# A change to a kernel

A Trainium2 kernel in Tile for eight cores. Each change is traced through the code before it is run; then its result is given, and at the end why.

## The inputs

From the reference program:

~~~python
kernel_name = 'mk_conv_preact_d1_conv_nchw768_r2_e411df'
_drawn_inputs = setup_float32
def setup_float32(seed: int=0):
    np.random.seed(seed)
    _w = jnp.asarray
    def _rec_inputs():
        import jax
        import jax.numpy as jnp
        _gk = jax.random.key(0)
        x = -0.0002221 + 1 * jax.random.normal(jax.random.fold_in(_gk, 1), (32, 384, 32, 32), jnp.float32)
        return x
    x = _rec_inputs()
    def _L0_conv_setup():
        import jax, jax.numpy as jnp
        import numpy as np
        DIM = 384
        HEADS = 12
        B, C, H, W = (32, DIM, 32, 32)
        key = jax.random.key(0)
        k1, k2, k3, k4 = jax.random.split(key, 4)
        x = jax.random.normal(k1, (B, C, H, W), dtype=jnp.float32)
        scale = 1.0 / np.sqrt(DIM)
        qkv_w = jax.random.normal(k2, (DIM, DIM), dtype=jnp.float32) * scale
        temp = jnp.ones((HEADS, 1), dtype=jnp.float32)
        out_w = jax.random.normal(k3, (DIM, DIM), dtype=jnp.float32) * scale
        out_b = jax.random.normal(k4, (DIM,), dtype=jnp.float32) * 0.01
        return {'x': x, 'qkv_w': qkv_w, 'temp': temp, 'out_w': out_w, 'out_b': out_b}
    _L0_conv_all = _L0_conv_setup()
    _L0_conv_in = {k: v for k, v in _L0_conv_all.items() if k in ('qkv_w', 'temp', 'out_w', 'out_b')}
    del _L0_conv_all
    return {'x': x, 'L0_conv_qkv_w': _L0_conv_in['qkv_w'], 'L0_conv_temp': _L0_conv_in['temp'], 'L0_conv_out_w': _L0_conv_in['out_w'], 'L0_conv_out_b': _L0_conv_in['out_b']}
def setup_float32(seed=0):
    import zlib
    import numpy as np
    out = dict(_drawn_inputs(seed))
    spreads = {'L0_conv_temp': (1.0, 0.6)}
    factors = {'L0_conv_out_b': 6.263}
    for name, (base, spread) in spreads.items():
        noise = np.random.default_rng([zlib.crc32(name.encode()), seed]).standard_normal(out[name].shape)
        drawn = base * np.exp(spread * noise) if base else spread * noise
        out[name] = jnp.asarray(drawn.astype(out[name].dtype))
    for name, factor in factors.items():
        out[name] = (out[name] * factor).astype(out[name].dtype)
    return out
def setup_inputs():
    return {k: jnp.asarray(v).astype(jnp.bfloat16) for k, v in setup_float32(0).items()}
~~~

## The kernel

This version passes the check below.

~~~python
from contextlib import ExitStack
from concourse import mybir
from concourse.libnrt import PhysicalAddress, get_dma_mask_from_physical, logical_to_physical_core_id
BF = mybir.dt.bfloat16
F32 = mybir.dt.float32
I32 = mybir.dt.int32
ET = mybir.EngineType
ALU = mybir.AluOpType
ACTF = mybir.ActivationFunctionType
AX = mybir.AxisListType
NB = 4
NLAND = 2
NWARM = 4
NPRE = 2
SEM = {}
FREE = 0
PIECES = [[(0, 1), (1, 3)], [(0, 2), (2, 3)]]
SEM = {}
FREE = 0
def pieces(b, u, s):
    if u:
        return [(0, 2), (2, 3)] if b + 1 < NB else [(0, 3)]
    return [(0, 1), (1, 3)] if s == 0 or b + 1 < NB else [(0, 3)]
def sender(s, u, k0):
    if (u, k0) == (1, 2):
        return min(s, 1)
    return min(s, 2) if (u, k0) == (0, 0) else s
for _b in range(NB):
    for _s in range(7):
        for _u in range(2):
            for _k, _ in PIECES[_u]:
                _g = sender(_s, _u, _k)
                if _g < _s:
                    SEM[_b, _s, _u, _k] = SEM[_b, _g, _u, _k]
                elif _b >= NLAND:
                    SEM[_b, _s, _u, _k] = SEM[_b - NLAND, _s, _u, _k]
                else:
                    SEM[_b, _s, _u, _k] = FREE
                    FREE += 1
def input_shard_spec():
    return {"x": (("core_a", "core_b", "hbm"), None, None, None)}
def _route(src, dst, node):
    return PhysicalAddress.from_phys(dst, node_id=node), get_dma_mask_from_physical(src, dst)
def kernel(tc, ins, outs):
    nc = tc.nc
    V, A, T, P = nc.vector, nc.scalar, nc.tensor, nc.gpsimd
    out = outs[0]
    o4 = out.rearrange("b (p k) (u v) w -> b u p k (v w)", k=3, u=2)
    x = ins["x"].rearrange("b (p k) h w -> b p k (h w)", k=3)
    with ExitStack() as es:
        cp = es.enter_context(tc.sbuf_pool(name="const", bufs=1))
        sb = es.enter_context(tc.sbuf_pool(name="sb", bufs=2))
        s1 = es.enter_context(tc.sbuf_pool(name="s1", bufs=1))
        ps = es.enter_context(tc.psum_pool(name="ps", bufs=1))
        def big(tag="e"):
            return ps.tile([128, 512], F32, tag=tag, name=tag, bufs=3)
        def small(shape, dt):
            return ps.tile(shape, dt, tag="sm", name="sm", bufs=2)
        xt = [cp.tile([128, 3, 1024], BF, name=f"x{b}") for b in range(NB)]
        land = [[cp.tile([128, 2, 1536], BF, name=f"land{r}_{s}") for s in range(7)] for r in range(NLAND)]
        qn = cp.tile([128, 3, 384], BF, name="qn")
        on = cp.tile([128, 3, 384], BF, name="on")
        tb = cp.tile([128, 12], BF, name="tb")
        bb = cp.tile([128, 3], BF, name="bb")
        for k in range(3):
            for u in range(2):
                nc.sync.dma_start(out=xt[0][:, k, u * 512:u * 512 + 512], in_=x[0, :, k, u * 512:u * 512 + 512])
        nc.sync.dma_start(out=qn[:], in_=ins["L0_conv_qkv_w"].rearrange("(j p) c -> p j c", p=128))
        nc.sync.dma_start(out=on[:], in_=ins["L0_conv_out_w"].rearrange("(p k) c -> p k c", k=3))
        nc.sync.dma_start(out=tb[:], in_=ins["L0_conv_temp"].rearrange("h o -> (h o)").partition_broadcast(128))
        nc.sync.dma_start(out=bb[:], in_=ins["L0_conv_out_b"].rearrange("(p k) -> p k", k=3))
        for b in range(1, NB):
            nc.sync.dma_start(out=xt[b][:], in_=x[b])
        ident = cp.tile([128, 128], BF, name="ident")
        G = cp.tile([128, 128], F32, name="G")
        G32 = cp.tile([128, 32], BF, name="G32")
        nth = cp.tile([128, 1], F32, name="nth")
        Ga = cp.tile([128, 128], F32, name="Ga")
        msk = cp.tile([128, 3, 12], F32, name="msk")
        msk2 = cp.tile([128, 2, 12], F32, name="msk2")
        E = cp.tile([128, 384], BF, name="E")
        ones = cp.tile([128, 128], BF, name="ones")
        wrm = cp.tile([128, 512], BF, name="wrm")
        eps5 = cp.tile([128, 2], F32, name="eps5")
        eps8 = cp.tile([128, 24], F32, name="eps8")
        zero = cp.tile([1, 128], BF, name="zero")
        mhalf = cp.tile([128, 1], F32, name="mhalf")
        scr = cp.tile([128, 1], F32, name="scr")
        piTs = [cp.tile([128, 1024], BF, name=f"piT{i}") for i in range(2)]
        V.memset(wrm[:].bitcast(F32), 0.5)
        V.memset(scr[:], 1.0)
        V.memset(eps5[:, 0:1], 0.0)
        V.memset(eps5[:, 1:2], 1e-5)
        V.memset(eps8[:], 1e-8)
        V.memset(mhalf[:], -0.5)
        V.memset(nth[:], 1.0 / 12288.0)
        V.memset(ones[:], 1.0)
        V.memset(zero[:], 0.0)
        for t in piTs:
            V.memset(t[:].bitcast(F32), 0.0)
        def band(t, pattern, mult, width):
            P.affine_select(out=t, in_=t, compare_op=ALU.is_ge, fill=0.0, base=0, pattern=pattern, channel_multiplier=mult)
            P.affine_select(out=t, in_=t, compare_op=ALU.is_ge, fill=0.0, base=width - 1,
                            pattern=[[-s, n] for s, n in pattern], channel_multiplier=-mult)
        P.memset(G32[:], 1.0)
        band(G32[:], [[-4, 32]], 1, 4)
        P.memset(ident[:], 1.0)
        band(ident[:], [[-1, 128]], 1, 1)
        P.memset(G[:], 0.25)
        band(G[:].rearrange("p (g f) -> p g f", f=4), [[-4, 32], [0, 4]], 1, 4)
        P.tensor_scalar(out=Ga[:], in0=G[:], scalar1=1.0 / 3072.0, scalar2=None, op0=ALU.mult)
        P.memset(msk[:], 1.0)
        band(msk[:], [[128, 3], [-32, 12]], 1, 32)
        def late_consts():
            P.memset(msk2[:], 1.0)
            band(msk2[:].rearrange("p a (j h) -> p (a j) h", h=4), [[0, 6], [-32, 4]], 1, 32)
            P.memset(E[:], 1.0)
            band(E[:], [[1, 384]], -32, 32)
        bias = cp.tile([128, 3], F32, name="bias")
        maskt = cp.tile([128, 3, 12], F32, name="maskt")
        w1T = cp.tile([128, 3, 384], BF, name="w1T")
        w2T = cp.tile([128, 3, 3, 128], BF, name="w2T")
        cc = es.enter_context(tc.collective(replica_groups=[list(range(8))],
                                            shared_outs=[t[:] for lr in land for t in lr],
                                            sems=FREE + NB - NLAND))
        def warm(n, width=512):
            if n:
                pd = big()
                for _ in range(n):
                    T.matmul(pd[:, :width], lhsT=wrm[:, :128], rhs=wrm[:, :width], start=True, stop=True)
        def bn(b, st, pieces, lo, hi):
            for n in range(lo, hi):
                k, a, e = pieces[n]
                V.bn_stats(out=st[:, n], in_=xt[b][:, k, a:e])
        FULL = [(k, u * 512, u * 512 + 512) for k in range(3) for u in range(2)]
        def fold(b, st, pg):
            mv = sb.tile([128, 2], F32, name="mv")
            nm = sb.tile([128, 1], F32, name="nm")
            ve = sb.tile([128, 1], F32, name="ve")
            rs = sb.tile([128, 1], F32, name="rs")
            mh = sb.tile([128, 2], BF, name="mh")
            gs = sb.tile([128, 2], F32, name="gs")
            wp = sb.tile([128, 3, 384], BF, name="wp")
            def aggr():
                V.bn_aggr(out=mv[:], in_=st[:])
            def ex2():
                V.scalar_tensor_tensor(out=mv[:, 1:2], in0=mv[:, 0:1], scalar=mv[:, 0:1], in1=mv[:, 1:2],
                                       op0=ALU.mult, op1=ALU.add)
            def group():
                T.matmul(pg[:], lhsT=G[:], rhs=eps5[:], start=True, stop=False)
                T.matmul(pg[:], lhsT=G[:], rhs=mv[:], start=False, stop=True)
            def evac():
                V.tensor_scalar(out=nm[:], in0=pg[:, 0:1], scalar1=pg[:, 0:1], scalar2=-1.0, op0=ALU.mult, op1=ALU.mult)
            def msq():
                V.tensor_copy(gs[:], pg[:])
            def var():
                V.tensor_scalar(out=ve[:], in0=nm[:], scalar1=(gs if b == 1 else pg)[:, 1:2], scalar2=1e-5, op0=ALU.add, op1=ALU.max)
                P.tensor_tensor(out=rs[:], in0=ve[:], in1=mhalf[:], op=ALU.pow)
            def mhi():
                V.tensor_copy(mh[:, 0:1], gs[:, 0:1])
            def mlo():
                V.tensor_tensor(out=mh[:, 1:2], in0=gs[:, 0:1], in1=mh[:, 0:1], op=ALU.subtract)
            def scale():
                for k in range(3):
                    (P if b == 1 else V).tensor_scalar(out=wp[:, k], in0=w1T[:, k], scalar1=rs[:], scalar2=None, op0=ALU.mult)
            return (wp, mh), [aggr, ex2, group, evac, msq, var, mhi, mlo, scale]
        def stats0():
            xb = xt[0]
            pg = small([128, 2], F32)
            px = small([128, 32], F32)
            late_consts()
            sa = sb.tile([128, 6], F32, name="sa")
            se2 = sb.tile([128, 1], F32, name="se2")
            S4 = sb.tile([128, 32, 4], F32, name="S4")
            ja = s1.tile([128, 512], BF, name="ja")
            jv = s1.tile([128, 512], BF, name="jv")
            for n, (k, a, e) in enumerate(FULL):
                for t in range(a, e, 128):
                    T.matmul(px[:], lhsT=xb[:, k, t:t + 128], rhs=G32[:], start=(n == 0 and t == a), stop=(n == 5 and t + 128 == e))
                if n < 5:
                    warm(1, 256)
                if n % 2:
                    A.activation(out=ja[:], in_=xb[:, k, a:e], func=ACTF.Square, accum_out=sa[:, n:n + 1])
                else:
                    V.scalar_tensor_tensor(out=jv[:], in0=xb[:, k, a:e], scalar=1.0, in1=xb[:, k, a:e], op0=ALU.mult,
                                           op1=ALU.mult, accum_out=sa[:, n:n + 1])
            V.tensor_copy(S4[:], px[:].unsqueeze(2).to_broadcast([128, 32, 4]))
            T.matmul(pg[:], lhsT=G[:], rhs=eps5[:], start=True, stop=False)
            V.tensor_reduce(out=se2[:], in_=sa[:], axis=AX.X, op=ALU.add)
            def w1tr(k):
                pt = big("em"[k % 2])[:].bitcast(BF)
                for j in range(3):
                    T.transpose(pt[:, j * 128:(j + 1) * 128], qn[:, j, k:384:3], ident[:])
                A.copy(w1T[:, k], pt[:, :384])
            T.matmul(pg[:, 0:1], lhsT=S4[:].rearrange("p g f -> p (g f)"), rhs=nth[:], start=False, stop=False)
            T.matmul(pg[:, 1:2], lhsT=Ga[:], rhs=se2[:], start=False, stop=True)
            w1tr(0)
            w1tr(1)
            w1tr(2)
            res, steps = fold(0, None, pg)
            for f in steps[3:]:
                f()
            V.tensor_copy(bias[:], bb[:])
            V.tensor_copy(maskt[:, 0], tb[:])
            for j in (2, 1, 0):
                V.tensor_tensor(out=maskt[:, j], in0=msk[:, j], in1=maskt[:, 0], op=ALU.mult)
            for j in range(3):
                pt = big("em"[j % 2])[:].bitcast(BF)
                for k in range(3):
                    T.transpose(pt[:, k * 128:(k + 1) * 128], on[:, k, j * 128:(j + 1) * 128], ident[:])
                A.mul(w2T[:, j].rearrange("p k m -> p (k m)"), pt[:, :384], -1.0)
            warm(NPRE)
            return res
        def sample(b, wp, mh, fill, more):
            xb = xt[b]
            if more:
                st1 = sb.tile([128, 6, 6], F32, name="st")
            nbn = iter(range(6))
            def stat(n=1):
                for _ in range(n if more else 0):
                    i = next(nbn)
                    bn(b + 1, st1, FULL, i, i + 1)
            w = sb.tile([128, 3, 1024], BF, name="w")
            wq = sb.tile([128, 3, 1024], BF, name="wq")
            wqT = sb.tile([128, 3, 8, 128], BF, name="wqT")
            nrm = sb.tile([128, 3, 2], F32, name="nrm")
            inv = sb.tile([128, 3], F32, name="inv")
            Bm = sb.tile([128, 3, 12], BF, name="Bm")
            nb = sb.tile([128, 3], F32, name="nb")
            pws, pts = {}, {}
            half = [slice(0, 512), slice(512, 1024)]
            def mm(j, u, ks=(0, 1, 2)):
                if 0 in ks:
                    pws[j, u] = big("em"[u])
                pw = pws[j, u]
                for k in ks:
                    T.matmul(pw[:], lhsT=wp[:, k, j * 128:(j + 1) * 128], rhs=xb[:, k, half[u]], start=(k == 0), stop=(k == 2))
            def sq(j, u):
                A.activation(out=wq[:, j, half[u]], in_=pws[j, u][:], func=ACTF.Square, bias=nb[:, j:j + 1],
                             accum_out=nrm[:, j, u:u + 1])
            def cpw(j, u, eng):
                if eng is not A:
                    eng.tensor_scalar(out=w[:, j, half[u]], in0=pws[j, u][:], scalar1=nb[:, j:j + 1], scalar2=None, op0=ALU.add)
                else:
                    A.activation(out=w[:, j, half[u]], in_=pws[j, u][:], func=ACTF.Identity, bias=nb[:, j:j + 1])
            def nadd(js):
                V.tensor_tensor(out=inv[:, js], in0=nrm[:, js, 0], in1=nrm[:, js, 1], op=ALU.add)
            def nmax(js):
                V.tensor_scalar(out=inv[:, js], in0=inv[:, js], scalar1=1e-24, scalar2=None, op0=ALU.max)
            def nboth(j):
                V.tensor_scalar(out=inv[:, j:j + 1], in0=nrm[:, j, 0:1], scalar1=nrm[:, j, 1:2], scalar2=1e-24,
                                op0=ALU.add, op1=ALU.max)
            def nrec(js):
                V.reciprocal(inv[:, js], inv[:, js])
            def nmask(js):
                n = js.stop - js.start
                V.tensor_tensor(out=Bm[:, js], in0=maskt[:, js], in1=inv[:, js].unsqueeze(2).to_broadcast([128, n, 12]),
                                op=ALU.mult)
            def tr(j):
                pt = pts[j] = big("eme"[j])[:].bitcast(BF)
                for t in range(8):
                    T.transpose(pt[:, t * 128:(t + 1) * 128], wq[:, j, t * 128:(t + 1) * 128], ident[:])
            def trc(j, eng, lo=0, hi=1024):
                o = wqT[:, j].rearrange("p t m -> p (t m)")[:, lo:hi]
                if eng is A:
                    A.copy(o, pts[j][:, lo:hi])
                else:
                    V.tensor_copy(o, pts[j][:, lo:hi])
            mm(0, 0, (0, 1))
            pb = small([128, 3, 2], F32)
            for j in range(3):
                for k in range(3):
                    T.matmul(pb[:, j], lhsT=wp[:, k, j * 128:(j + 1) * 128], rhs=mh[:], start=(k == 0), stop=(k == 2))
            mm(0, 0, (2,))
            V.tensor_reduce(out=nb[:], in_=pb[:], axis=AX.X, op=ALU.add, negate=True)
            for j, u in ((0, 1), (1, 0), (1, 1), (2, 0), (2, 1)):
                mm(j, u)
            for j in range(3):
                for u in range(2):
                    sq(j, u)
            js01, js2 = slice(0, 2), slice(2, 3)
            pss = small([128, 8, 12], F32)
            res = steps = None
            def step(i):
                if more:
                    steps[i]()
            if b:
                stat(2)
                cpw(0, 0, V)
                stat()
                cpw(0, 1, V)
                cpw(1, 0, V)
            else:
                res, steps = fold(1, st1, small([128, 2], F32))
                stat(4)
                cpw(0, 0, V)
                stat()
            nadd(js01)
            nmax(js01)
            nrec(js01)
            nmask(js01)
            if b == 0:
                stat()
            nboth(2)
            if b == 0:
                step(0)
            nrec(js2)
            nmask(js2)
            tr(0)
            if b:
                cpw(1, 1, A)
            else:
                step(1)
                cpw(0, 1, A)
                cpw(1, 0, A)
            cpw(2, 0, A)
            T.matmul(pss[:].rearrange("p t h -> p (t h)"), lhsT=zero[:], rhs=zero[:, :96], start=True, stop=False)
            for j in range(3):
                for t in range(8):
                    T.matmul(pss[:, t], lhsT=wq[:, j, t * 128:(t + 1) * 128], rhs=Bm[:, j], start=False,
                             stop=(j == 2 and t == 7))
            tr(1)
            if b == 0:
                step(2)
            tr(2)
            if b:
                trc(0, V)
            if b == 1:
                warm(1)
            mx = sb.tile([128, 8], F32, name="mx")
            V.tensor_reduce(out=mx[:], in_=pss[:], axis=AX.X, op=ALU.max)
            sc = sb.tile([128, 8, 12], F32, name="sc")
            V.tensor_tensor(out=sc[:], in0=pss[:], in1=mx[:].unsqueeze(2).to_broadcast([128, 8, 12]), op=ALU.subtract)
            A.activation(out=sc[:], in_=sc[:], func=ACTF.Exp)
            if b:
                stat()
            trc(1, A)
            if b:
                trc(2, A)
            else:
                trc(2, A, 0, 512)
            fill(False)
            cpw(2, 1, A)
            if b == 0:
                cpw(1, 1, A)
            fill(True)
            pd = small([128, 2, 12], F32)
            T.matmul(pd[:].rearrange("p a h -> p (a h)"), lhsT=G[:], rhs=eps8[:], start=True, stop=False)
            se = sb.tile([128, 8], F32, name="se")
            V.tensor_reduce(out=se[:], in_=sc[:], axis=AX.X, op=ALU.add)
            if b == 0:
                step(3)
            V.reciprocal(se[:], se[:])
            if b == 0:
                step(4)
            pi = sb.tile([128, 8, 12], BF, name="pi")
            V.tensor_tensor(out=pi[:], in0=sc[:], in1=se[:].unsqueeze(2).to_broadcast([128, 8, 12]), op=ALU.mult)
            piT = piTs[b % 2]
            ptp = small([12, 1024], BF)
            for t in range(8):
                T.transpose(ptp[:, t * 128:(t + 1) * 128], pi[:, t], ident[:])
            if b:
                stat()
            else:
                step(5)
                trc(0, V)
                trc(2, V, 512, 1024)
            V.tensor_copy(piT[0:12, :512], ptp[:, :512])
            if b:
                A.copy(piT[0:12, 512:], ptp[:, 512:])
                stat()
            else:
                V.tensor_copy(piT[0:12, 512:], ptp[:, 512:])
            y = sb.tile([128, 3, 1024], BF, name="y")
            ot = sb.tile([128, 2, 3, 512], BF, name="ot")
            pps, pos, pbs = {}, {}, {}
            pooled = [(1, 0), (1, 1)] if more else []
            def expand(u, j):
                pps[u, j] = big()
                T.matmul(pps[u, j][:], lhsT=E[:, j * 128:(j + 1) * 128], rhs=piT[:, half[u]], start=True, stop=True)
            def resid(u, k):
                pos[u, k] = big("m")
                if (u, k) not in pooled:
                    T.matmul(pos[u, k][:], lhsT=ident[:], rhs=xb[:, k, half[u]], start=True, stop=False)
            def pe(u, j):
                pbs[u, j] = sb.tile([128, 512], BF, tag="pb", name="pb", bufs=4)
                if b:
                    A.mul(pbs[u, j][:], pps[u, j][:], na[:, j:j + 1])
                else:
                    A.copy(pbs[u, j][:], pps[u, j][:])
            def ym(u, j):
                V.tensor_tensor(out=y[:, j, half[u]], in0=w[:, j, half[u]], in1=pbs[u, j][:], op=ALU.mult)
            def yd(u, j):
                V.scalar_tensor_tensor(out=y[:, j, half[u]], in0=pps[u, j][:], scalar=na[:, j:j + 1], in1=w[:, j, half[u]],
                                       op0=ALU.mult, op1=ALU.mult)
            def mm2(u, k, js):
                if u == 1:
                    resid(1, k)
                for j in js:
                    T.matmul(pos[u, k][:], lhsT=ow[:, j, k], rhs=y[:, j, half[u]],
                             start=((u, k) in pooled and j == js[0]), stop=(j == js[-1]))
            def ev(u, k):
                if (u, k) in pooled:
                    tmp = sb.tile([128, 512], BF, tag="tmp", name="tmp", bufs=3)
                    A.activation(out=tmp[:], in_=pos[u, k][:], func=ACTF.Identity, bias=bias[:, k:k + 1])
                    P.tensor_tensor(out=ot[:, u, k], in0=tmp[:], in1=xb[:, k, half[u]], op=ALU.add)
                else:
                    A.activation(out=ot[:, u, k], in_=pos[u, k][:], func=ACTF.Identity, bias=bias[:, k:k + 1])
            for t in range(8):
                T.matmul(pd[:], lhsT=ones[:], rhs=pi[:, t].unsqueeze(1).to_broadcast([128, 2, 12]), start=False, stop=False)
            for j in (0, 1, 2) if b else (1, 0, 2):
                for t in range(8):
                    T.matmul(pd[:, 0, 4 * j:4 * j + 4], lhsT=wqT[:, j, t], rhs=pi[:, t, 4 * j:4 * j + 4],
                             start=False, stop=(j == 2 and t == 7))
            for j in range(3):
                expand(0, j)
            if b:
                for k in range(3):
                    resid(0, k)
            else:
                for j in range(3):
                    pe(0, j)
                for k in range(2):
                    resid(0, k)
                    expand(1, k)
            dm = sb.tile([128, 2, 3, 4], F32, name="dm")
            ds = sb.tile([128, 2, 3], F32, name="ds")
            na = sb.tile([128, 3], F32, name="na")
            if b and more:
                res, steps = fold(b + 1, st1, small([128, 2], F32))
            V.tensor_tensor(out=dm[:].rearrange("p a j h -> p a (j h)"), in0=pd[:], in1=msk2[:], op=ALU.mult)
            if b:
                step(0)
            V.tensor_reduce(out=ds[:], in_=dm[:], axis=AX.X, op=ALU.add)
            if b:
                step(1)
            V.reciprocal(na[:], ds[:, 0])
            V.tensor_tensor(out=na[:], in0=ds[:, 1], in1=na[:], op=ALU.mult)
            if b == 0:
                ow = s1.tile([128, 3, 3, 128], BF, name="ow")
                def fw(j, ks, eng):
                    if eng is A:
                        A.mul(ow[:, j, ks], w2T[:, j, ks], na[:, j:j + 1])
                    else:
                        V.tensor_scalar(out=ow[:, j, ks], in0=w2T[:, j, ks], scalar1=na[:, j:j + 1], scalar2=None, op0=ALU.mult)
                k0, k12 = slice(0, 1), slice(1, 3)
                js = (0, 1, 2)
                fw(0, k0, V)
                fw(1, k0, V)
                ym(0, 0)
                ym(0, 1)
                fw(2, k0, A)
                ym(0, 2)
                for j in js:
                    T.matmul(pos[0, 0][:], lhsT=ow[:, j, 0], rhs=y[:, j, half[0]], start=False, stop=(j == 2))
                expand(1, 2)
                fw(2, k12, A)
                fw(0, k12, V)
                fw(1, k12, V)
                pe(1, 0)
                V.tensor_tensor(out=y[:, 2, half[1]], in0=pps[1, 2][:], in1=w[:, 2, half[1]], op=ALU.mult)
                step(6)
                ev(0, 0)
                mm2(0, 1, js)
                pe(1, 1)
                ym(1, 0)
                step(7)
                ym(1, 1)
                step(8)
                ev(0, 1)
                resid(0, 2)
                mm2(0, 2, js)
                ev(0, 2)
            else:
                ow = w2T
                js = (1, 0, 2)
                yd(0, 1)
                for j in (0, 2):
                    pe(0, j)
                step(2)
                step(3)
                ym(0, 0)
                step(4)
                ym(0, 2)
                step(5)
                expand(1, 1)
                for n, j in enumerate(js):
                    T.matmul(pos[0, 0][:], lhsT=ow[:, j, 0], rhs=y[:, j, half[0]], start=False, stop=(j == js[-1]))
                    if n < 2:
                        expand(1, (0, 2)[n])
                pe(1, 0)
                pe(1, 2)
                ev(0, 0)
                yd(1, 1)
                step(6)
                ym(1, 0)
                step(7)
                ym(1, 2)
                step(8)
                for k in (1, 2):
                    mm2(0, k, js)
                    ev(0, k)
            exchange(b, ot, (0, 0, 3))
            for k in range(2):
                mm2(1, k, js)
                ev(1, k)
            def rest(evac):
                if evac:
                    ev(1, 2)
                    exchange(b, ot, (1, 2, 3) if more else (1, 0, 3))
                else:
                    mm2(1, 2, js)
            if more:
                exchange(b, ot, (1, 0, 2))
            else:
                rest(False)
                rest(True)
            return ot, rest, res
        def exchange(b, ot, part):
            lr = land[b % NLAND]
            cut = [(part[0], k0, k1) for k0, k1 in PIECES[part[0]] if part[1] <= k0 and k1 <= part[2]]
            for arm in tc.SwitchCoreId([ET.Pool, ET.SP]):
                me = arm.logical % 8
                six = range(1, 7)
                base = arm.logical - me
                def own(u, k0, k1):
                    nc.sync.dma_start(out=o4[b, u, :, k0:k1], in_=ot[:, u, k0:k1])
                def engines(s):
                    src = logical_to_physical_core_id(base + 1 + s, arm.node_id_4)
                    return bin(get_dma_mask_from_physical(src, arm.pa.phys)).count("1")
                def got(s, u, k0, k1):
                    piece = lr[s][:, u, k0 * 512:k1 * 512]
                    for p0, p1 in PIECES[u]:
                        senders = [r for r in range(7) if sender(r, u, p0) == s]
                        if senders and k0 <= p0 and p1 <= k1:
                            cc.wait_inc(cc.sems[SEM[b, s, u, p0]], sum(engines(r) for r in senders),
                                        acquire=[lr[r][:, u, p0 * 512:p1 * 512] for r in senders])
                    nc.sync.dma_start(out=o4[4 * (s + 1) + b, u, :, k0:k1],
                                      in_=piece.rearrange("p (k f) -> p k f", f=512))
                if me == 0:
                    if part == (0, 0, 3) and b == 0:
                        cc.wait_entry_barrier(synchronizes=[])
                        own(0, 0, 1)
                        got(0, 0, 0, 1)
                        got(1, 0, 0, 1)
                        own(0, 1, 2)
                        own(0, 2, 3)
                        got(2, 0, 0, 1)
                        got(0, 0, 1, 3)
                        for s in range(3, 7):
                            got(s, 0, 0, 1)
                        for s in six:
                            got(s, 0, 1, 3)
                    else:
                        for p in cut:
                            own(*p)
                        for p in cut:
                            got(0, *p)
                        for p in cut:
                            for s in six:
                                got(s, *p)
                    if part == (1, 2, 3) and 0 < b <= NB - NLAND:
                        for s in range(7):
                            dst = logical_to_physical_core_id(base + 1 + s, arm.node_id_4)
                            pa, mask = _route(arm.pa.phys, dst, arm.node_id_4)
                            cc.remote_sem_update(cc.sems[FREE + b - 1], pid=pa.pnc, routing_id=pa.rid,
                                             dma_engine_mask=mask & -mask, release=[land[(b - 1) % NLAND][s][:]])
                else:
                    dst = logical_to_physical_core_id(base, arm.node_id_4)
                    pa, mask = _route(arm.pa.phys, dst, arm.node_id_4)
                    if b >= NLAND and part == (0, 0, 3):
                        cc.wait_inc(cc.sems[FREE + b - NLAND], 1, acquire=[], block_collective=True)
                    for u, k0, k1 in cut:
                        cc.remote_dma(lr[me - 1][:, u, k0 * 512:k1 * 512], ot[:, u, k0:k1].rearrange("p k f -> p (k f)"),
                                      remote_sem=cc.sems[SEM[b, me - 1, u, k0]], pid=pa.pnc,
                                      routing_id=pa.rid, dma_engine_mask=mask)
        with tc.manual_schedule(engines={ET.PE, ET.Activation, ET.DVE, ET.Pool}):
            A.activation(out=scr[:], in_=scr[:], func=ACTF.Exp)
            warm(NWARM)
            nxt = stats0()
            fill = lambda evac: None
            for b in range(NB):
                ot, rest, nxt = sample(b, *nxt, fill, b + 1 < NB)
                fill = rest or (lambda evac: None)
~~~

## The check

Each version is built for the chip and then run in the instruction-level simulator with its race detector on. The run must end, and the outputs must be finite and agree with the reference within bounds. A version can fail by a data race, a semaphore race, a deadlock, NaN or inf, wrong values, a read of memory that it has not written, or a refusal by the build. The simulator fills memory that was never written with NaN and refuses most reads of bytes that still belong to an earlier tile. Tile gives a tile its slot at its first write; tiles of one tag take their slots in the order in which the code first writes them, while other ready work may be reordered; a deadlock over slots is found when the kernel is built. The race detector takes semaphore waits and drains, with what follows from them, as order. Queue order serves between TensorE's matmuls and transposes, except in the row-tile case below; on another engine it does not order a compute instruction's write after an earlier compute instruction's read, whatever the distance. It also counts as data races, when nothing orders them, two engines on one PSUM bank and 32-partition quadrant, reads included; two matmuls from different row tiles of one tiling mode into one bank and quadrant; and two Pool instructions in which different Q7 cores both read or both write the same 16 partitions, the cores being counted from each operand's start partition. A wait on an engine's compute instruction covers its earlier compute instructions. Most reads of SBUF or PSUM bytes last written under another tensor's name are refused, padding included.

## Change 1, to the kernel above

~~~diff
--- before.py
+++ after.py
@@ -1,4 +1,5 @@
 from contextlib import ExitStack
+from functools import partial
 from concourse import mybir
 from concourse.libnrt import PhysicalAddress, get_dma_mask_from_physical, logical_to_physical_core_id
 BF = mybir.dt.bfloat16
@@ -12,15 +13,11 @@
 NLAND = 2
 NWARM = 4
 NPRE = 2
-SEM = {}
-FREE = 0
 PIECES = [[(0, 1), (1, 3)], [(0, 2), (2, 3)]]
 SEM = {}
 FREE = 0
-def pieces(b, u, s):
-    if u:
-        return [(0, 2), (2, 3)] if b + 1 < NB else [(0, 3)]
-    return [(0, 1), (1, 3)] if s == 0 or b + 1 < NB else [(0, 3)]
+def pieces(b, s, u):
+    return [(0, 1), (1, 2), (2, 3)] if (b, s, u) == (0, 0, 0) else PIECES[u]
 def sender(s, u, k0):
     if (u, k0) == (1, 2):
         return min(s, 1)
@@ -28,7 +25,7 @@
 for _b in range(NB):
     for _s in range(7):
         for _u in range(2):
-            for _k, _ in PIECES[_u]:
+            for _k, _ in pieces(_b, _s, _u):
                 _g = sender(_s, _u, _k)
                 if _g < _s:
                     SEM[_b, _s, _u, _k] = SEM[_b, _g, _u, _k]
@@ -316,6 +313,8 @@
             cpw(2, 0, A)
             T.matmul(pss[:].rearrange("p t h -> p (t h)"), lhsT=zero[:], rhs=zero[:, :96], start=True, stop=False)
             for j in range(3):
+                if j == 2:
+                    fill(0)
                 for t in range(8):
                     T.matmul(pss[:, t], lhsT=wq[:, j, t * 128:(t + 1) * 128], rhs=Bm[:, j], start=False,
                              stop=(j == 2 and t == 7))
@@ -325,8 +324,6 @@
             tr(2)
             if b:
                 trc(0, V)
-            if b == 1:
-                warm(1)
             mx = sb.tile([128, 8], F32, name="mx")
             V.tensor_reduce(out=mx[:], in_=pss[:], axis=AX.X, op=ALU.max)
             sc = sb.tile([128, 8, 12], F32, name="sc")
@@ -339,13 +336,13 @@
                 trc(2, A)
             else:
                 trc(2, A, 0, 512)
-            fill(False)
-            cpw(2, 1, A)
-            if b == 0:
-                cpw(1, 1, A)
-            fill(True)
             pd = small([128, 2, 12], F32)
             T.matmul(pd[:].rearrange("p a h -> p (a h)"), lhsT=G[:], rhs=eps8[:], start=True, stop=False)
+            fill(1)
+            cpw(2, 1, A)
+            if b == 0:
+                cpw(1, 1, A)
+            fill(2)
             se = sb.tile([128, 8], F32, name="se")
             V.tensor_reduce(out=se[:], in_=sc[:], axis=AX.X, op=ALU.add)
             if b == 0:
@@ -393,8 +390,8 @@
             def yd(u, j):
                 V.scalar_tensor_tensor(out=y[:, j, half[u]], in0=pps[u, j][:], scalar=na[:, j:j + 1], in1=w[:, j, half[u]],
                                        op0=ALU.mult, op1=ALU.mult)
-            def mm2(u, k, js):
-                if u == 1:
+            def mm2(u, k, js, fresh=True):
+                if u == 1 and fresh:
                     resid(1, k)
                 for j in js:
                     T.matmul(pos[u, k][:], lhsT=ow[:, j, k], rhs=y[:, j, half[u]],
@@ -504,59 +501,74 @@
             for k in range(2):
                 mm2(1, k, js)
                 ev(1, k)
-            def rest(evac):
-                if evac:
+            def rest(stage):
+                if stage == 0:
+                    resid(1, 2)
+                elif stage == 1:
+                    mm2(1, 2, js, False)
+                else:
                     ev(1, 2)
                     exchange(b, ot, (1, 2, 3) if more else (1, 0, 3))
-                else:
-                    mm2(1, 2, js)
             if more:
                 exchange(b, ot, (1, 0, 2))
             else:
-                rest(False)
-                rest(True)
+                for stage in range(3):
+                    rest(stage)
             return ot, rest, res
+        six = range(1, 7)
+        def send_own(b, ot, u, k0, k1):
+            nc.sync.dma_start(out=o4[b, u, :, k0:k1], in_=ot[:, u, k0:k1])
+        def send_got(arm, b, s, u, k0, k1):
+            base = arm.logical - arm.logical % 8
+            lr = land[b % NLAND]
+            def engines(r):
+                src = logical_to_physical_core_id(base + 1 + r, arm.node_id_4)
+                return bin(get_dma_mask_from_physical(src, arm.pa.phys)).count("1")
+            for p0, p1 in pieces(b, s, u):
+                senders = [r for r in range(7) if sender(r, u, p0) == s]
+                if senders and k0 <= p0 and p1 <= k1:
+                    cc.wait_inc(cc.sems[SEM[b, s, u, p0]], sum(engines(r) for r in senders),
+                                acquire=[lr[r][:, u, p0 * 512:p1 * 512] for r in senders])
+            nc.sync.dma_start(out=o4[4 * (s + 1) + b, u, :, k0:k1],
+                              in_=lr[s][:, u, k0 * 512:k1 * 512].rearrange("p (k f) -> p k f", f=512))
+        late = []
         def exchange(b, ot, part):
             lr = land[b % NLAND]
-            cut = [(part[0], k0, k1) for k0, k1 in PIECES[part[0]] if part[1] <= k0 and k1 <= part[2]]
+            def cut(s=1):
+                return [(part[0], k0, k1) for k0, k1 in pieces(b, s, part[0]) if part[1] <= k0 and k1 <= part[2]]
+            if part == (1, 2, 3):
+                late.append((b, ot, part))
             for arm in tc.SwitchCoreId([ET.Pool, ET.SP]):
                 me = arm.logical % 8
-                six = range(1, 7)
                 base = arm.logical - me
-                def own(u, k0, k1):
-                    nc.sync.dma_start(out=o4[b, u, :, k0:k1], in_=ot[:, u, k0:k1])
-                def engines(s):
-                    src = logical_to_physical_core_id(base + 1 + s, arm.node_id_4)
-                    return bin(get_dma_mask_from_physical(src, arm.pa.phys)).count("1")
-                def got(s, u, k0, k1):
-                    piece = lr[s][:, u, k0 * 512:k1 * 512]
-                    for p0, p1 in PIECES[u]:
-                        senders = [r for r in range(7) if sender(r, u, p0) == s]
-                        if senders and k0 <= p0 and p1 <= k1:
-                            cc.wait_inc(cc.sems[SEM[b, s, u, p0]], sum(engines(r) for r in senders),
-                                        acquire=[lr[r][:, u, p0 * 512:p1 * 512] for r in senders])
-                    nc.sync.dma_start(out=o4[4 * (s + 1) + b, u, :, k0:k1],
-                                      in_=piece.rearrange("p (k f) -> p k f", f=512))
                 if me == 0:
+                    own = partial(send_own, b, ot)
+                    got = partial(send_got, arm, b)
                     if part == (0, 0, 3) and b == 0:
                         cc.wait_entry_barrier(synchronizes=[])
                         own(0, 0, 1)
                         got(0, 0, 0, 1)
                         got(1, 0, 0, 1)
                         own(0, 1, 2)
+                        got(0, 0, 1, 2)
                         own(0, 2, 3)
                         got(2, 0, 0, 1)
-                        got(0, 0, 1, 3)
+                        got(0, 0, 2, 3)
                         for s in range(3, 7):
                             got(s, 0, 0, 1)
                         for s in six:
                             got(s, 0, 1, 3)
-                    else:
-                        for p in cut:
+                    elif part != (1, 2, 3):
+                        for prev, pot, where in late:
+                            if prev == b - 1 and part == (0, 0, 3):
+                                send_own(prev, pot, *where)
+                                for s in range(7):
+                                    send_got(arm, prev, s, *where)
+                        for p in cut():
                             own(*p)
-                        for p in cut:
+                        for p in cut():
                             got(0, *p)
-                        for p in cut:
+                        for p in cut():
                             for s in six:
                                 got(s, *p)
                     if part == (1, 2, 3) and 0 < b <= NB - NLAND:
@@ -570,7 +582,7 @@
                     pa, mask = _route(arm.pa.phys, dst, arm.node_id_4)
                     if b >= NLAND and part == (0, 0, 3):
                         cc.wait_inc(cc.sems[FREE + b - NLAND], 1, acquire=[], block_collective=True)
-                    for u, k0, k1 in cut:
+                    for u, k0, k1 in cut(me - 1):
                         cc.remote_dma(lr[me - 1][:, u, k0 * 512:k1 * 512], ot[:, u, k0:k1].rearrange("p k f -> p (k f)"),
                                       remote_sem=cc.sems[SEM[b, me - 1, u, k0]], pid=pa.pnc,
                                       routing_id=pa.rid, dma_engine_mask=mask)
@@ -578,7 +590,7 @@
             A.activation(out=scr[:], in_=scr[:], func=ACTF.Exp)
             warm(NWARM)
             nxt = stats0()
-            fill = lambda evac: None
+            fill = lambda stage: None
             for b in range(NB):
                 ot, rest, nxt = sample(b, *nxt, fill, b + 1 < NB)
-                fill = rest or (lambda evac: None)
+                fill = rest or (lambda stage: None)
~~~

### Trace

1. The diff, hunk by hunk.
   - Import of `partial`. The duplicate `SEM`/`FREE` go. `pieces(b, s, u)` returns three pieces for (0,0,0), else `PIECES[u]`.
   - The `SEM` loop runs over `pieces(_b, _s, _u)`.
   - `fill(0)` sits before the j=2 matmuls into `pss` (PSUM tag "m", through `resid`).
   - `warm(1)` at b=1 goes (tag "e").
   - `pd` (tag "sm") is opened before `fill(1)`; `fill(2)` follows the `cpw` calls.
   - `mm2` gets `fresh`; `rest` gets three stages.
   - `send_own`, `send_got` and `late` are new. Core 0's stores for part (1,2,3) move into the next sample's `exchange(b, ot, (0, 0, 3))`.
   - Senders use `cut(me - 1)`; the two default lambdas are renamed.

2. Semaphore table. For b=0, s=0, u=0 the keys are k=0,1,2, and `sender(0,0,k)` is 0 each time, so three indices are taken.
   - Per landing set before: u=0,k=0 gives 3 (s=0,1,2), k=1 gives 7; u=1,k=0 gives 7, k=2 gives 2. That is 19, so FREE was 38. Now it is 39, and `sems=FREE + NB - NLAND` is 41, below the 256 the Trainium skill gives per core.
   - b=2, s=0, u=0 asks for k=0 and 1 only, both present in b=0. b=1 and b=3 never use three pieces. No key is missing.

3. Does the split piece match at both ends? The core with me=1 runs `cut(0)`, giving (0,0,1),(0,1,2),(0,2,3), and raises `SEM[0,0,0,0]`, `[..1]`, `[..2]`. Core 0 runs `got(0,0,0,1)`, `got(0,0,1,2)`, `got(0,0,2,3)`.
   - In `got(0,0,1,2)` the only piece with `k0 <= p0 and p1 <= k1` is (1,2). Its senders are `[0]`, and the acquire is `lr[0][:, 0, 512:1024]`, the bytes that the remote DMA wrote. The third is the same over 1024:1536.
   - me=2 has s=1 and sends (0,1),(1,3); core 0 does `got(1,0,0,1)` and `got(1,0,1,3)`. `got(2,0,0,1)` waits for senders 2..6 on the shared index, and s=3..6 then find no senders and only store.
   - All 1536 columns of u=0 are waited for and stored.

4. Later samples. For b=1, part (0,0,3), `cut()` takes s=1 and gives (0,0,1),(0,1,3); senders get the same list for any s. Part (1,0,2) gives (1,0,2). Part (1,0,3) at b=3 gives (1,0,2),(1,2,3). Both ends agree.

5. Are the deferred stores complete? `late.append((b, ot, part))` runs in `exchange(b, ot, (1,2,3))`, reached from `fill(2)` in sample b+1, ahead of that sample's `exchange(.., (0,0,3))`. There `prev == b - 1` selects exactly one entry.
   - First trip: b=1 handles prev=0. Middle: b=2 handles prev=1. Last: b=3 handles prev=2. Sample 3 calls `exchange` with (1,0,3), not deferred and not appended.
   - `send_own(prev, pot, 1, 2, 3)` and seven `send_got(arm, prev, s, 1, 2, 3)` use `land[prev % NLAND]`. s=0 waits for `[0]`, s=1 for 1..6, the rest store behind that wait. Every output block is written once.

6. Can landing memory be released before the deferred reads? The release is in part (1,2,3) with `release=[land[(b - 1) % NLAND][s][:]]`.
   - b=1: it frees land[0]. The last reads of sample 0's data are the deferred ones in `exchange(1, .., (0,0,3))`, traced earlier than `exchange(1, .., (1,2,3))`, so they belong to the accesses the release covers.
   - b=2: it frees land[1]; the deferred reads of sample 1 are in `exchange(2, .., (0,0,3))`, again earlier. The deferral moves by one exchange and stays on the right side.

7. Can a reused semaphore meet the wrong increments? `SEM[2,s,1,2]` is `SEM[0,s,1,2]`. A sender's b=2 increment follows its `cc.wait_inc(cc.sems[FREE + b - NLAND], 1, ...)`, index FREE+0, raised by core 0 at b=1 after the deferred waits and reads of step 6. For b=3 the index is FREE+1, raised at b=2 after sample 1's deferred waits. The two generations remain apart.

8. Could core 0 and the senders now wait in a ring? Core 0's deferred wait for sample 1 comes in `exchange(2, .., (0,0,3))`. Senders issue that data in `exchange(1, .., (1,2,3))`, before they reach their own b=2 wait. That b=2 wait needs only core 0's release at b=1, which sits in core 0's `exchange(1, .., (1,2,3))`, before its deferred wait. Its predecessors there need data of samples 0 and 1 only, up to part (1,0,2). The b=3 wait likewise needs nothing of b=3. No ring closes.

9. `ot` has two slots in `sb`. The deferred read of ot(b) is in sample b+1; ot(b+2), the next tenant of that slot, is first written in sample b+2. The deferred DMA is an accessor, so the slot's release waits for it, and that DMA needs nothing from sample b+2.

10. PSUM tag "m", three slots, samples b≥1. First writes: pws(0,1), pws(1,1), pws(2,1), then, newly, previous `pos[1,2]`, then `tr(1)`. Formerly `tr(1)` came first.
   - pos[1,2] takes pws(0,1)'s slot. Its readers are `sq(0,1)` and `cpw(0,1,V)`, both coded ahead of `nmask`.
   - `tr(1)` now needs pws(1,1)'s slot. Does the TensorE queue then block something that frees it? The readers are `sq(1,1)` and `cpw(1, 1, A)`; the latter follows `tr(0)` in code, precedes `tr(1)`, and waits only for matmuls and `nb`. It comes ahead of the Exp that depends on `pss`. No cycle.
   - `resid(0,0)` then needs `trc(1,A)`; the others need `cpw(2,1,A)` and `ev(1,2)`. All are earlier on ScalarE, fed by earlier TensorE work. In sample 0 `fill` is the no-op lambda.

11. Does splitting the accumulation break it? `resid(1,2)` issues start=True, stop=False; (1,2) is not in `pooled`, so `mm2(1, 2, js, False)` uses start=False throughout and adds. The Trainium skill's PSUM page says a `first_mm` clears bits over its own 2 KiB bank; `pss`, the transposes and `pd` lie in other tiles, hence other banks. The operands `xb`, `ident`, `y`, `ow` are closures of the earlier sample; `y` has two slots and its next tenant is two samples on.

12. `pd` opened early, tag "sm" with two slots. For b≥1 the order is pb, pss, pd, ptp; pd takes pb's slot, read only by the `nb` reduction. At b=0 the order pb, pss, pg, pd, ptp is unchanged, since the no-op fill emits nothing. `ptp` still waits on the `pss` readers. At b=1 without `warm(1)`, `expand(0,0)` takes an "e" slot one turn earlier: pws(2,0)'s, read by `sq(2,0)` and `cpw(2,0,A)`, both earlier on ScalarE.

13. Last sample: `for stage in range(3): rest(stage)` gives `resid`, `mm2` without `fresh`, `ev`, then `exchange(b, ot, (1,0,3))`. The value equals the old two-call form.

14. Remaining point: at b=0, part (1,2,3), core 0's arm emits no instruction. The Trainium skill does not say how an empty arm is treated; the printed lines show no operation left dangling by it.

15. Weighing. Semaphore generations, landing slots, `ot` slots and bank turnover all stay ordered. The riskiest new access is the deferred read of `land` in the next sample, closed by the release being traced only in that sample's (1,2,3) exchange. The empty arm is a small residual risk. The forecast is a pass.

Verdict before the run: it passes the check (chance of passing: 87 in 100).

### Result

The version passed the check.

## Why change 1 passed

A near version failed with a semaphore race:

~~~text
concourse.bass_interp.WorkerRaceCondition: Worker process crashed during simulation: 1 (exit code 1)
Worker 1 raised bass_rust.SemaphoreRace: SP (I-114465) waits for semaphore $105 collective_4_88 >= 8, which can be met part-way through core 1 (I-5016) (incremented it to 16): on hardware the wait may pass before all of it has landed.
~~~

From that version to this one (the hunks that bear on the fault; one other is left out):

~~~diff
--- before.py
+++ after.py
@@ -515,4 +516,20 @@
                     rest(stage)
             return ot, rest, res
+        six = range(1, 7)
+        def send_own(b, ot, u, k0, k1):
+            nc.sync.dma_start(out=o4[b, u, :, k0:k1], in_=ot[:, u, k0:k1])
+        def send_got(arm, b, s, u, k0, k1):
+            base = arm.logical - arm.logical % 8
+            lr = land[b % NLAND]
+            def engines(r):
+                src = logical_to_physical_core_id(base + 1 + r, arm.node_id_4)
+                return bin(get_dma_mask_from_physical(src, arm.pa.phys)).count("1")
+            for p0, p1 in pieces(b, s, u):
+                senders = [r for r in range(7) if sender(r, u, p0) == s]
+                if senders and k0 <= p0 and p1 <= k1:
+                    cc.wait_inc(cc.sems[SEM[b, s, u, p0]], sum(engines(r) for r in senders),
+                                acquire=[lr[r][:, u, p0 * 512:p1 * 512] for r in senders])
+            nc.sync.dma_start(out=o4[4 * (s + 1) + b, u, :, k0:k1],
+                              in_=lr[s][:, u, k0 * 512:k1 * 512].rearrange("p (k f) -> p k f", f=512))
         late = []
         def exchange(b, ot, part):
@@ -520,23 +537,12 @@
             def cut(s=1):
                 return [(part[0], k0, k1) for k0, k1 in pieces(b, s, part[0]) if part[1] <= k0 and k1 <= part[2]]
+            if part == (1, 2, 3):
+                late.append((b, ot, part))
             for arm in tc.SwitchCoreId([ET.Pool, ET.SP]):
                 me = arm.logical % 8
-                six = range(1, 7)
                 base = arm.logical - me
-                def own(u, k0, k1):
-                    nc.sync.dma_start(out=o4[b, u, :, k0:k1], in_=ot[:, u, k0:k1])
-                def engines(s):
-                    src = logical_to_physical_core_id(base + 1 + s, arm.node_id_4)
-                    return bin(get_dma_mask_from_physical(src, arm.pa.phys)).count("1")
-                def got(s, u, k0, k1):
-                    piece = lr[s][:, u, k0 * 512:k1 * 512]
-                    for p0, p1 in pieces(b, s, u):
-                        senders = [r for r in range(7) if sender(r, u, p0) == s]
-                        if senders and k0 <= p0 and p1 <= k1:
-                            cc.wait_inc(cc.sems[SEM[b, s, u, p0]], sum(engines(r) for r in senders),
-                                        acquire=[lr[r][:, u, p0 * 512:p1 * 512] for r in senders])
-                    nc.sync.dma_start(out=o4[4 * (s + 1) + b, u, :, k0:k1],
-                                      in_=piece.rearrange("p (k f) -> p k f", f=512))
                 if me == 0:
+                    own = partial(send_own, b, ot)
+                    got = partial(send_got, arm, b)
                     if part == (0, 0, 3) and b == 0:
                         cc.wait_entry_barrier(synchronizes=[])
@@ -554,6 +560,9 @@
                             got(s, 0, 1, 3)
                     elif part != (1, 2, 3):
-                        if late:
-                            late.pop()()
+                        for prev, pot, where in late:
+                            if prev == b - 1 and part == (0, 0, 3):
+                                send_own(prev, pot, *where)
+                                for s in range(7):
+                                    send_got(arm, prev, s, *where)
                         for p in cut():
                             own(*p)
@@ -563,10 +572,4 @@
                             for s in six:
                                 got(s, *p)
-                    else:
-                        def rest():
-                            own(*part)
-                            for s in range(7):
-                                got(s, *part)
-                        late.append(rest)
                     if part == (1, 2, 3) and 0 < b <= NB - NLAND:
                         for s in range(7):
~~~

The place where this could most easily have broken is the count announced for core 0's postponed stores. It is `sum(engines(r) for r in senders)`, where `engines` counts the bits of `get_dma_mask_from_physical(src, arm.pa.phys)`, so it is sure to be right only if `arm` is the arm of core 0.

In the near version, `rest` was a closure made inside `for arm in tc.SwitchCoreId(...)`. It ran from `late.pop()()` in a later `exchange` call. Its `got` and `engines` read `arm` and `base` from the earlier call, whose loop had ended, so `arm` was that loop's last arm. By Python's late binding, the mask was then taken towards another core. The message fits: a wait for 8 on a semaphore that core 1 takes to 16. The message does not name the source line, but every wait that was not postponed took its count while `arm` was core 0's, as in the version that passed, so this wait is a postponed one.

Here `late` holds plain data, and `send_got(arm, prev, s, *where)` passes the arm being traced; `base` and `engines` are computed from that argument. The sender's mask runs from its own core to core 0, so the counts agree.

The deciding rule comes from the message: a wait must not be satisfiable part-way through an increment. The Trainium skill's DMA page agrees that only the full count means the data landed. The release, `release=[land[(b - 1) % NLAND][s][:]]`, still follows the postponed reads.

On a chip. No chip run of this version is shown, and a pass in the simulator leaves that open.

The trace in hindsight. The forecast was right, but its reasons were incomplete. Step 5 quoted `send_got` and settled which senders and buffers are awaited, yet no step tested which arm the engine count uses, the point on which the near version failed. Steps 6 to 8 on landing reuse hold.

Step 12's "`ptp` still waits on the `pss` readers" is false for b=0 as a statement about slots: with the order pb, pss, pg, pd, ptp over two slots, `ptp` takes the slot of `pg` and `pd` takes that of `pss`. There `ptp` comes after those readers through `pi` and through `pd` ahead of it in the TensorE queue.

Step 14 left open the arm without instructions at b=0; the pass settles it for this kernel. Step 2's 19, 38, 39 and 41 recount correctly.

To carry over. When communication code inside a per-core arm is postponed to a later call, check which arm each captured name refers to when it finally runs, and recompute the awaited engine count for that source and destination.
